# A change to a kernel

A Trainium2 kernel in Tile for eight cores. Each change is traced through the code before it is run; then its result is given, and at the end why.

## The inputs

From the reference program:

~~~python
kernel_name = 'mk_macaron_d1_jaxref_r8_24dc01'
~~~

The reference program's inputs, by name, type and shape, before any split over the cores:

~~~text
L0_attn_x: bfloat16 [4, 512, 128]
L0_attn_Wk: bfloat16 [128, 128]
L0_attn_Wq: bfloat16 [128, 128]
L0_attn_Wv: bfloat16 [128, 128]
L0_attn_Wa: bfloat16 [128, 128]
L0_attn_Wb: bfloat16 [128, 128]
L0_ffn_Wqkv: bfloat16 [6, 128, 3072]
L0_ffn_q_scale: bfloat16 [6, 64]
L0_ffn_k_scale: bfloat16 [6, 64]
L0_ffn_Wo: bfloat16 [6, 1024, 128]
L0_ffn_ln_g: bfloat16 [6, 128]
L0_ffn_ln_b: bfloat16 [6, 128]
L0_ffn_W1: bfloat16 [6, 128, 682]
L0_ffn_b1: bfloat16 [6, 682]
L0_ffn_W2: bfloat16 [6, 341, 128]
L0_ffn_b2: bfloat16 [6, 128]
~~~

## The kernel

This version passes the check below.

~~~python
import numpy as np
import ml_dtypes
import concourse.bass as bass
from concourse import mybir
BF = mybir.dt.bfloat16
F32 = mybir.dt.float32
AF = mybir.ActivationFunctionType
OP = mybir.AluOpType
AX = mybir.AxisListType
BFN = ml_dtypes.bfloat16
DEPTH = 6
NH = 34
MB = 162
EXP_SET = "natural_log_exp_and_others"
GELU_SET = "gelu_and_others"
GROUPS = [list(range(8))]
def input_shard_spec():
    return {"L0_attn_x": (("core_a", "core_b"), None, None)}
def _tables():
    half = np.arange(0, 64, 2, dtype=np.float64)
    inv_freq = 1.0 / 10000.0 ** (half / 64)
    base = (half + 0.4 * 64) / (1.4 * 64)
    def rot(pos, inv, mul):
        m = np.zeros((64, 64))
        th = pos * inv_freq
        sc = base ** (pos / 16.0)
        sc = (1.0 / sc if inv else sc) * mul
        i = np.arange(32)
        m[i, i] = np.cos(th) * sc
        m[i, i + 32] = -np.sin(th) * sc
        m[i + 32, i + 32] = np.cos(th) * sc
        m[i + 32, i] = np.sin(th) * sc
        out = np.zeros((128, 128))
        out[:64, :64] = m.T
        out[64:, 64:] = m.T
        return out
    rope = np.zeros((2, 128, 32, 128))
    for p in range(32):
        rope[0, :, p, :] = rot(p, False, 8.0)
        rope[1, :, p, :] = rot(p, True, 1.0)
    t = {"rope": rope.reshape(2, 128, 32 * 128).astype(BFN)}
    NEG = -1e30
    i = np.arange(32)[:, None]
    j = np.arange(32)[None, :]
    prev = np.where(j >= i, 0.0, NEG)
    own = np.where(j <= i, 0.0, NEG)
    ms = np.zeros((2, 128, 64))
    for par in range(2):
        for w in range(4):
            pv = np.full((32, 32), NEG) if (par == 0 and w == 0) else prev
            ms[par, w * 32:(w + 1) * 32, :32] = pv
            ms[par, w * 32:(w + 1) * 32, 32:] = own
    t["pt"] = ms.astype(BFN)
    t["flag"] = np.stack([np.zeros((128, 1)), np.ones((128, 1))]).astype(np.float32)
    sel = np.zeros((128, 8, 32))
    for b in range(8):
        for e in range(2):
            sel[e * 64:(e + 1) * 64, b, 2 * b + e] = 1.0
    selT = np.zeros((128, 2, 8, 128))
    for b in range(8):
        for e in range(2):
            selT[2 * b + e, 0, b, e * 64:(e + 1) * 64] = 1.0
            selT[32 + 2 * b + e, 1, b, e * 64:(e + 1) * 64] = 1.0
    oneh = np.zeros((128, 4, MB))
    for i in range(4):
        oneh[i, i, :] = 1.0
    cen = np.eye(128) - 1.0 / 128
    one = np.full((128, 128), 1.0 / 128)
    t["csta"] = np.concatenate([np.eye(128), cen, one, sel.reshape(128, 256), rot(-32, True, 1.0)], axis=1).astype(BFN)
    t["cstb"] = np.concatenate([selT.reshape(128, 2048), oneh.reshape(128, 4 * MB)], axis=1).astype(BFN)
    t["cstf"] = np.concatenate([np.eye(128), cen, one], axis=1).astype(np.float32)
    return t
def kernel(tc, ins, outs):
    nc = tc.nc
    out = outs[0]
    tb = {k: nc.inline_tensor(v, name="tbl_" + k) for k, v in _tables().items()}
    pid = nc.partition_id()
    par = pid % 2
    ACT, DVE, PE = mybir.EngineType.Activation, mybir.EngineType.DVE, mybir.EngineType.PE
    from contextlib import ExitStack
    with ExitStack() as es:
        cp = es.enter_context(tc.tile_pool(name="const", bufs=1))
        wk = es.enter_context(tc.tile_pool(name="work", bufs=2))
        st = es.enter_context(tc.tile_pool(name="state", bufs=2))
        ps = es.enter_context(tc.tile_pool(name="psb", bufs=3, space=bass.MemoryType.PSUM))
        pss = es.enter_context(tc.tile_pool(name="pss", bufs=2, space=bass.MemoryType.PSUM))
        def big():
            return ps.tile([128, 1024], F32, name="big")
        def sm():
            return pss.tile([128, 512], F32, name="sm")
        x_in = ins["L0_attn_x"]
        xr = x_in[0]
        xt = cp.tile([128, 2, 128], BF, name="xt")
        xh = cp.tile([NH, 128], BF, name="xh")
        csta = cp.tile([128, 128 * 4 + 256], BF, name="csta")
        cstb = cp.tile([128, 2048 + 4 * MB], BF, name="cstb")
        cstf = cp.tile([128, 384], F32, name="cstf")
        flag = cp.tile([128, 1], F32, name="flag")
        ptab0 = cp.tile([128, 64], BF, name="ptab0")
        ptab1 = cp.tile([128, 64], BF, name="ptab1")
        wp = es.enter_context(tc.tile_pool(name="wq", bufs=3))
        wq_tiles = []
        def load_wq(k):
            if k < 2 * DEPTH:
                t_ = wp.tile([128, 3072], BF, name="wqkv")
                nc.sync.dma_start(out=t_[:], in_=ins["L0_ffn_Wqkv"][k % DEPTH])
                wq_tiles.append(t_)
        rope = [cp.tile([128, 32, 128], BF, name=f"rope{i}") for i in range(2)]
        w1 = [cp.tile([128, 682], BF, name=f"w1_{l}") for l in range(DEPTH)]
        wo = [cp.tile([128, 8, 128], BF, name=f"wo{l}") for l in range(DEPTH)]
        w2 = [cp.tile([114, 3, 128], BF, name=f"w2_{l}") for l in range(DEPTH)]
        vrow = cp.tile([24, 128], BF, name="vrow")
        btab = cp.tile([128, DEPTH, 2, 128], BF, name="btab")
        b2t = cp.tile([128, DEPTH, 128], BF, name="b2t")
        nc.vector.memset(btab[:], 0.0)
        nc.vector.memset(b2t[:], 0.0)
        nc.sync.dma_start(out=xt[:], in_=xr[bass.ds(par * 256, 256), :].rearrange("(t p) d -> p t d", p=128))
        nc.sync.dma_start(out=xh[:], in_=xr[bass.ds(par * 222, NH), :])
        nc.sync.dma_start(out=csta[:], in_=tb["csta"][:])
        nc.scalar.dma_start(out=vrow[0:6, 0:64], in_=ins["L0_ffn_q_scale"][:, :])
        nc.scalar.dma_start(out=vrow[0:6, 64:128], in_=ins["L0_ffn_q_scale"][:, :])
        nc.scalar.dma_start(out=vrow[6:12, 0:64], in_=ins["L0_ffn_k_scale"][:, :])
        nc.scalar.dma_start(out=vrow[6:12, 64:128], in_=ins["L0_ffn_k_scale"][:, :])
        nc.scalar.dma_start(out=vrow[12:18, :], in_=ins["L0_ffn_ln_g"][:, :])
        nc.scalar.dma_start(out=vrow[18:24, :], in_=ins["L0_ffn_ln_b"][:, :])
        nc.sync.dma_start(out=cstf[:], in_=tb["cstf"][:])
        nc.sync.dma_start(out=flag[:], in_=tb["flag"][bass.ds(par, 1)].rearrange("o p c -> (o p) c"))
        load_wq(0)
        nc.sync.dma_start(out=cstb[:], in_=tb["cstb"][:])
        for i in (1, 0):
            nc.sync.dma_start(out=rope[i][:], in_=tb["rope"][i].rearrange("p (a b) -> p a b", b=128))
        nc.sync.dma_start(out=ptab0[:], in_=tb["pt"][bass.ds(par, 1)].rearrange("o p c -> (o p) c"))
        nc.sync.dma_start(out=ptab1[:], in_=tb["pt"][1])
        for i, r0 in enumerate((0, 114, 227)):
            nc.gpsimd.dma_start(out=btab[i:i + 1, :, :, 0:114], in_=ins["L0_ffn_b1"][:, :].rearrange("l (h f) -> l h f", h=2)[:, :, r0:r0 + 114].unsqueeze(0))
        nc.gpsimd.dma_start(out=b2t[3:4, :, :], in_=ins["L0_ffn_b2"][:, :].unsqueeze(0))
        load_wq(1)
        for l in range(DEPTH):
            nc.sync.dma_start(out=wo[l][:], in_=ins["L0_ffn_Wo"][l].rearrange("(b p) m -> p b m", p=128))
            nc.sync.dma_start(out=w1[l][:], in_=ins["L0_ffn_W1"][l])
            for i, r0 in enumerate((0, 114, 227)):
                nc.sync.dma_start(out=w2[l][:, i, :], in_=ins["L0_ffn_W2"][l][r0:r0 + 114, :])
        wat = {}
        for k in ("Wk", "Wq", "Wv", "Wa", "Wb"):
            wat[k] = cp.tile([128, 128], BF, name="at_" + k)
            nc.sync.dma_start(out=wat[k][:], in_=ins["L0_attn_" + k][:, :])
        ident = csta[:, 0:128]
        cen = csta[:, 128:256]
        onesd = csta[:, 256:384]
        shift = csta[:, 640:768]
        sel = csta[:, 384:640].rearrange("p (b m) -> p b m", b=8)
        selT = cstb[:, 0:2048].rearrange("p (k b m) -> p k b m", k=2, b=8)
        oneh = cstb[:, 2048:2048 + 4 * MB].rearrange("p (l m) -> p l m", l=4)
        identf = cstf[:, 0:128]
        cenf = cstf[:, 128:256]
        onesf = cstf[:, 256:384]
        epsn = cp.tile([128, 1], F32, name="epsn")
        nc.vector.memset(epsn[:], 1e-5)
        lnb8 = cp.tile([128, 1], F32, name="lnb8")
        nc.vector.memset(lnb8[:], float(8.0 * np.log(2.0)))
        rrt = [cp.tile([128, 160], BF, name=f"rr{t}") for t in range(2)]
        sqq1 = cp.tile([128, 8, 160], BF, name="sqq1")
        for t in range(2):
            nc.vector.memset(rrt[t][:], 0.0)
        nc.vector.memset(sqq1[:], 0.0)
        qsf = cp.tile([128, 2, DEPTH], F32, name="qsf")
        qinv = cp.tile([128, 2, DEPTH], F32, name="qinv")
        tmpq = cp.tile([128, 2, DEPTH], F32, name="tmpq")
        selq = cp.tile([128, 2, DEPTH, 8, 32], BF, name="selq")
        lng = cp.tile([128, 2, DEPTH], F32, name="lng")
        lnbz = cp.tile([128, DEPTH, 3, 32], BF, name="lnbz")
        nc.vector.memset(lnbz[:], 0.0)
        def prep_vec():
            vp = pss.tile([128, 1024], BF, name="smt", tag="sm")
            nc.tensor.transpose(vp[:, 0:24], vrow[:], ident[0:24, 0:24])
            nc.vector.tensor_copy(qsf[:].rearrange("p a l -> p (a l)"), vp[:, 0:12])
            nc.vector.tensor_copy(lng[:].rearrange("p a l -> p (a l)"), vp[:, 12:24])
            nc.vector.tensor_tensor(tmpq[:], qsf[:], qsf[:], OP.mult)
            nc.vector.tensor_scalar(tmpq[:], tmpq[:], float(2.0 ** -80), float(2.0 ** -39), OP.is_lt, OP.mult)
            nc.vector.tensor_tensor(qsf[:], qsf[:], tmpq[:], OP.add)
            nc.vector.tensor_tensor(tmpq[:], qsf[:], qsf[:], OP.mult)
            nc.vector.reciprocal(qinv[:], tmpq[:])
        def prep_lnb():
            for i in range(3):
                nc.vector.tensor_copy(lnbz[:, :, i, i], lng[:, 1, :])
        def prep_sel(l):
            for i in range(2):
                nc.vector.tensor_scalar(selq[:, i, l], sel, qinv[:, i, l:l + 1], None, OP.mult)
        def prep_ffn(l):
            bp = sm()
            for h in range(2):
                for i, r0 in enumerate((0, 114, 227)):
                    nc.tensor.matmul(bp[0:32, h * 128:h * 128 + 114], lnbz[:, l, i, :], w1[l][:, h * 341 + r0:h * 341 + r0 + 114], start=(i == 0), stop=(i == 2))
            bv = btab[0:3, l, :, 0:114]
            nc.vector.tensor_tensor(bv, bv, bp[0:3, 0:256].rearrange("p (h f) -> p h f", h=2)[:, :, 0:114], OP.add)
            nc.vector.tensor_scalar(w1[l][:], w1[l][:], lng[:, 0, l:l + 1], None, OP.mult)
            nc.vector.memset(w2[l][0:1, 2, :], 0.0)
        XF = cp.tile([128, 290], F32, name="XF")
        def load_x():
            tp = pss.tile([128, 1024], BF, name="smt", tag="sm")
            nc.tensor.transpose(tp[:, 0:NH], xh[:], ident[0:NH, 0:NH])
            nc.tensor.transpose(tp[:, NH:NH + 128], xt[:, 0, :], ident)
            nc.tensor.transpose(tp[:, NH + 128:NH + 256], xt[:, 1, :], ident)
            nc.vector.tensor_copy(XF[:], tp[:, 0:290])
        def rstd_of(var_ps, n, tag):
            pool = cp if tag == "m" else wk
            lv = pool.tile([128, n], F32, name="lv" + tag, tag="lv" + tag)
            nc.scalar.activation(lv[:], var_ps, AF.Ln, bias=epsn[:])
            rs = pool.tile([128, n], F32, name="rs" + tag, tag="rs" + tag)
            nc.scalar.activation(rs[:], lv[:], AF.Exp, scale=-0.5)
            return rs
        def ln_fm(dst, src, n, fill=None):
            xc = sm()
            vp = xc[:, 256:256 + n] if n <= 256 else sm()[:, 0:n]
            nc.tensor.matmul(xc[:, 0:n], cenf, src, start=True, stop=True)
            if fill:
                warm(*fill)
            sq = cp.tile([128, 290], F32, name="lnsq", tag="lnsq")
            nc.scalar.activation(sq[:, 0:n], xc[:, 0:n], AF.Square)
            nc.tensor.matmul(vp, onesf, sq[:, 0:n], start=True, stop=True)
            if fill:
                warm(*fill)
            lv = cp.tile([128, 290], F32, name="lvm", tag="lvm")
            nc.scalar.activation(lv[:, 0:n], vp, AF.Ln, bias=epsn[:])
            rs = cp.tile([128, 290], F32, name="rsm", tag="rsm")
            nc.scalar.activation(rs[:, 0:n], lv[:, 0:n], AF.Exp, scale=-0.5)
            nc.vector.tensor_tensor(dst, xc[:, 0:n], rs[:, 0:n], OP.mult)
        wf = {k: cp.tile([128, 128], F32, name="atf_" + k) for k in wat}
        t1 = cp.tile([128, 128], F32, name="t1")
        G = cp.tile([128, 128], F32, name="G")
        wbT = cp.tile([128, 128], F32, name="wbT")
        Hm = cp.tile([128, 128], BF, name="Hm")
        def prep_att(step):
            if step == 1:
                for k in wat:
                    nc.vector.tensor_copy(wf[k][:], wat[k][:])
                return
            p = sm()
            if step == 2:
                nc.tensor.matmul(p[:, 0:128], wf["Wa"][:], wf["Wq"][:], start=True, stop=True)
                nc.tensor.transpose(p[:, 128:256], wf["Wb"][:], identf)
                nc.vector.tensor_copy(t1[:], p[:, 0:128])
                nc.vector.tensor_copy(wbT[:], p[:, 128:256])
            elif step == 3:
                nc.tensor.matmul(p[:, 0:128], wf["Wk"][:], t1[:], start=True, stop=True)
                nc.tensor.matmul(p[:, 128:256], wf["Wv"][:], wbT[:], start=True, stop=True)
                nc.vector.tensor_copy(G[:], p[:, 0:128])
                nc.vector.tensor_copy(Hm[:], p[:, 128:256])
        def warm(dst, n):
            for _ in range(n):
                nc.tensor.matmul(dst, ident, cstb[:, 0:512], start=True, stop=True)
        class Tile_:
            def __init__(self, t, l, X, Xm, Xn, sh):
                self.hp, self.Ob = None, None
                self.t, self.l, self.X, self.Xm, self.Xn, self.sh = t, l, X, Xm, Xn, sh
                self.w = wq_tiles[sh["k"]]
                self.nk = 160 if t else 128
                self.k0 = 128 * t
                self.ko = 32 if t else 0
            def K(self):
                xs, rawk, w, l = self.sh["xs"], self.sh["rawk"], self.w, self.l
                pk = big()
                c0 = self.k0 + self.ko
                if self.t and self.l > 0:
                    warm(pk[:, 0:512], 1)
                for b in range(8):
                    nc.tensor.matmul(pk[:, b * 128:(b + 1) * 128], w[:, 1024 + b * 128:1024 + (b + 1) * 128], xs[:, c0:c0 + 128], start=True, stop=True)
                if self.t:
                    ph = sm()
                    for b in range(8):
                        nc.tensor.matmul(ph[:, b * 32:(b + 1) * 32], w[:, 1024 + b * 128:1024 + (b + 1) * 128], xs[:, 128:160], start=True, stop=True)
                nc.scalar.activation(rawk[:, :, c0:c0 + 128], pk[:].rearrange("p (b c) -> p b c", b=8), AF.Identity, scale=qsf[:, 1, l:l + 1])
                if self.t:
                    nc.vector.tensor_scalar(rawk[:, :, 128:160], ph[:, 0:256].rearrange("p (b c) -> p b c", b=8), qsf[:, 1, l:l + 1], None, OP.mult)
            def SK(self):
                rawk, sqk, l, nk = self.sh["rawk"], self.sh["sqk"], self.l, self.nk
                a, e = self.k0, self.k0 + nk
                nc.vector.tensor_tensor(sqk[:, :, a:e], rawk[:, :, a:e], rawk[:, :, a:e], OP.mult)
            def NK(self):
                rawk, sqk, l, nk = self.sh["rawk"], self.sh["sqk"], self.l, self.nk
                a, e = self.k0, self.k0 + nk
                self.n2 = sm()
                for b in range(8):
                    nc.tensor.matmul(self.n2[32:64, 0:nk], selq[:, 1, l, b, :], sqk[:, b, a:e], start=(b == 0), stop=(b == 7))
            def Q(self):
                xs, w, l = self.sh["xs"], self.w, self.l
                m0 = 32 + 128 * self.t
                p = big()
                for b in range(8):
                    nc.tensor.matmul(p[:, b * 128:(b + 1) * 128], w[:, b * 128:(b + 1) * 128], xs[:, m0:m0 + 128], start=True, stop=True)
                self.rawq = wk.tile([128, 8, 128], BF, name="rawq")
                nc.scalar.activation(self.rawq[:].rearrange("p b c -> p (b c)"), p[:], AF.Identity, scale=qsf[:, 0, l:l + 1])
            def SQ(self):
                l, nk, rawq = self.l, self.nk, self.rawq
                if self.t:
                    sqq = sqq1
                    nc.vector.tensor_tensor(sqq1[:, :, 32:160], rawq[:], rawq[:], OP.mult)
                else:
                    sqq = wk.tile([128, 8, 128], BF, name="sqq0", bufs=1)
                    nc.vector.tensor_tensor(sqq[:], rawq[:], rawq[:], OP.mult)
                self.sqq = sqq
            def NQ(self):
                l, nk, sqq = self.l, self.nk, self.sqq
                for b in range(8):
                    nc.tensor.matmul(self.n2[0:32, 0:nk], selq[:, 0, l, b, :], sqq[:, b, :], start=(b == 0), stop=(b == 7))
                self.nf = wk.tile([64, 160], F32, name="nf")
                nc.vector.tensor_scalar(self.nf[:, 0:nk], self.n2[0:64, 0:nk], 1e-24, None, OP.max)
            def NR(self):
                nk = self.nk
                lnn = wk.tile([64, 160], F32, name="lnn")
                nc.scalar.activation(lnn[:, 0:nk], self.nf[:, 0:nk], AF.Ln, scale=65536.0)
                nc.scalar.activation(rrt[self.t][0:64, 0:nk], lnn[:, 0:nk], AF.Exp, bias=lnb8[0:64], scale=-0.5)
            def VM(self, hh):
                if hh == 0:
                    self.v2 = wk.tile([128, 4, 512], BF, name="v2")
                    self.vp = {}
                xs, w = self.sh["xs"], self.w
                p = self.vp[hh] = big()
                for wl in (2 * hh, 2 * hh + 1):
                    g = 4 * self.t + wl
                    for e in range(2):
                        wv = w[:, 2048:3072].rearrange("p (b f) -> p b f", f=128)[:, :, e * 64:(e + 1) * 64]
                        nc.tensor.matmul(p[e * 64:(e + 1) * 64, (wl % 2) * 512:(wl % 2) * 512 + 512], xs[:, g * 32:g * 32 + 64], wv, start=True, stop=True)
            def VE(self, hh):
                nc.scalar.activation(self.v2[:, 2 * hh:2 * hh + 2, :], self.vp[hh][:].rearrange("p (a b) -> p a b", a=2), AF.Copy)
            def PF(self):
                if self.sh["k"] < DEPTH:
                    if self.l == 0:
                        prep_lnb()
                    prep_ffn(self.l)
                    if 1 <= self.l <= 3:
                        prep_att(self.l)
            def OW(self, n):
                if self.Ob is None:
                    self.Ob = big()
                warm(self.Ob[:, 0:512], n)
            def GA(self):
                self.hp = big()
            def GX(self, n):
                warm(self.hp[:, 0:512], n)
            def HK(self):
                rawk, rr = self.sh["rawk"], rrt[self.t]
                c0 = self.k0 + self.ko
                if self.t:
                    ph = sm()
                    for b in range(8):
                        nc.tensor.matmul(ph[:, b * 32:(b + 1) * 32], selT[:, 1, b, :], rr[:, 0:32], start=True, stop=True)
                    rh = rawk[:, :, 128:160]
                    nc.vector.tensor_tensor(rh, rh, ph[:, 0:256].rearrange("p (b c) -> p b c", b=8), OP.mult)
                p = big()
                for b in range(8):
                    nc.tensor.matmul(p[:, b * 128:(b + 1) * 128], selT[:, 1, b, :], rr[:, self.ko:self.ko + 128], start=True, stop=True)
                rk = rawk[:, :, c0:c0 + 128]
                nc.vector.tensor_tensor(rk, rk, p[:].rearrange("p (b c) -> p b c", b=8), OP.mult)
            def HQ(self):
                p = big()
                for b in range(8):
                    nc.tensor.matmul(p[:, b * 128:(b + 1) * 128], selT[:, 0, b, :], rrt[self.t][:, self.ko:self.ko + 128], start=True, stop=True)
                rq = self.rawq[:].rearrange("p b c -> p (b c)")
                nc.vector.tensor_tensor(rq, rq, p[:], OP.mult)
            def RO(self):
                KK, rw = self.sh["KK"], self.sh["rawk"][:].rearrange("p b (w i) -> p b w i", i=32)
                p = big()
                rv = rw.rearrange("p b w i -> p w b i")
                if self.t:
                    ph = sm()
                    for i in range(32):
                        dst = p[:, (i // 12) * 512 + (i % 12) * 40:(i // 12) * 512 + (i % 12) * 40 + 40] if i < 24 else ph[:, (i - 24) * 40:(i - 23) * 40]
                        nc.tensor.matmul(dst, rope[1][:, i, :], rv[:, 4:9, :, i], start=True, stop=True)
                    kv = KK[:, 1, 4:9].rearrange("p w b i -> p (w b) i")
                    nc.scalar.activation(kv[:, :, 0:24].rearrange("p c (h i) -> p c h i", h=2),
                                         p[:].rearrange("p (h x) -> p h x", h=2)[:, :, 0:480].rearrange("p h (i c) -> p c h i", c=40), AF.Copy)
                    nc.scalar.activation(kv[:, :, 24:32], ph[:, 0:320].rearrange("p (i c) -> p c i", c=40), AF.Copy)
                else:
                    warm(p[:, 0:512], 1)
                    for i in range(32):
                        nc.tensor.matmul(p[:, i * 32:(i + 1) * 32], rope[1][:, i, :], rv[:, 0:4, :, i], start=True, stop=True)
                    nc.scalar.activation(KK[:, 1, 0:4].rearrange("p w b i -> p (w b) i"), p[:].rearrange("p (i c) -> p c i", i=32), AF.Copy)
            def RP(self):
                KK, g0 = self.sh["KK"], 4 * self.t
                p = big()
                src = KK[:, 1, g0:g0 + 4].rearrange("p w b i -> p (w b i)")
                for h in range(2):
                    nc.tensor.matmul(p[:, h * 512:(h + 1) * 512], shift, src[:, h * 512:(h + 1) * 512], start=True, stop=True)
                nc.scalar.activation(KK[:, 0, g0 + 1:g0 + 5].rearrange("p w b i -> p (w b i)"), p[:], AF.Copy)
            def RQ(self):
                self.qq = wk.tile([128, 8, 4, 32], BF, name="qq")
                p = big()
                qw = self.rawq[:].rearrange("p b (w i) -> p b w i", i=32)
                for i in range(32):
                    nc.tensor.matmul(p[:, i * 32:(i + 1) * 32], rope[0][:, i, :], qw[:, :, :, i], start=True, stop=True)
                nc.scalar.activation(self.qq[:].rearrange("p b w i -> p (b w) i"), p[:].rearrange("p (i c) -> p c i", i=32), AF.Copy)
            def scores(self, last):
                mS = ptab1 if self.t else ptab0
                S = big()
                for e in range(2):
                    nc.tensor.matmul(S[:, e * 512:(e + 1) * 512].rearrange("p (b j) -> p b j", j=64), ident, mS[:].unsqueeze(1).to_broadcast([128, 8, 64]), start=True, stop=False)
                for b in range(8):
                    for wl in range(4):
                        for e in range(2):
                            r0 = e * 64
                            oc = e * 512 + b * 64
                            nc.tensor.matmul(S[wl * 32:wl * 32 + 32, oc:oc + 64].rearrange("p (a j) -> p a j", a=2), self.qq[r0:r0 + 64, b, wl, :], self.sh["KK"][r0:r0 + 64, :, 4 * self.t + wl + 1, b, :], start=False, stop=(last and b == 7))
                return S
            def S1(self):
                S = self.scores(True)
                self.nmax = wk.tile([128, 16], BF, name="nmax")
                nc.vector.tensor_reduce(self.nmax[:], S[:].rearrange("p (h j) -> p h j", j=64), AX.X, OP.max, negate=True)
            def S2(self):
                self.S = self.scores(False)
            def EX(self):
                S = self.S
                for e in range(2):
                    nc.tensor.matmul(S[:, e * 512:(e + 1) * 512].rearrange("p (b j) -> p b j", j=64), ident, self.nmax[:, e * 8:(e + 1) * 8].unsqueeze(2).to_broadcast([128, 8, 64]), start=False, stop=True)
                self.P = wk.tile([128, 2, 64, 8], BF, name="P")
                nc.scalar.activation(self.P[:].rearrange("p e j b -> p e b j"), S[:].rearrange("p (e b j) -> p e b j", e=2, j=64), AF.Exp)
            def SM(self):
                P = self.P
                den = wk.tile([128, 16], F32, name="den")
                rden = wk.tile([128, 16], BF, name="rden")
                nc.vector.tensor_reduce(den[:].rearrange("p (e b) -> p e b", e=2), P[:].rearrange("p e j b -> p e b j"), AX.X, OP.add)
                with nc.allow_low_precision("softmax row factor"):
                    nc.vector.reciprocal(rden[:], den[:])
                nc.vector.tensor_tensor(P[:], P[:], rden[:].rearrange("p (e b) -> p e b", e=2).unsqueeze(2).to_broadcast([128, 2, 64, 8]), OP.mult)
            def TR(self):
                pb = pss.tile([128, 8, 128], BF, name="smt", tag="sm")
                for b in range(8):
                    nc.tensor.transpose(pb[:, b, :], self.P[:].rearrange("p e j b -> p b (e j)")[:, b], ident)
                self.PT = wk.tile([128, 8, 128], BF, name="PT")
                nc.vector.tensor_copy(self.PT[:], pb[:])
            def O(self):
                O = self.Ob if self.Ob is not None else big()
                Ov = O[:].rearrange("p (b c) -> p b c", b=8)
                for wl in range(4):
                    for b in range(8):
                        for e in range(2):
                            r0 = e * 64
                            nc.tensor.matmul(Ov[r0:r0 + 64, b, wl * 32:wl * 32 + 32], self.v2[r0:r0 + 64, wl, b * 64:(b + 1) * 64], self.PT[r0:r0 + 64, b, wl * 32:wl * 32 + 32], start=True, stop=True)
                self.Os = wk.tile([128, 8, 128], BF, name="Os")
                nc.scalar.activation(self.Os[:], Ov, AF.Copy)
            def W(self):
                wop = sm()
                for b in range(8):
                    nc.tensor.matmul(wop[:, 0:128], wo[self.l][:, b, :], self.Os[:, b, :], start=(b == 0), stop=(b == 7))
                X, Xm, a0 = self.X, self.Xm, NH + 128 * self.t
                if self.t == 0:
                    xs2 = self.xs2
                    nc.vector.tensor_tensor(xs2[0:64, 33:161], X[0:64, a0:a0 + 128], wop[0:64, 0:128], OP.add)
                    nc.vector.tensor_tensor(xs2[64:128, 34:162], X[64:128, a0:a0 + 128], wop[64:128, 0:128], OP.add)
                self.wop = wop
                if self.t == 1:
                    self.WX()
            def WX(self):
                a0 = NH + 128 * self.t
                nc.vector.tensor_tensor(self.Xm[:, a0:a0 + 128], self.X[:, a0:a0 + 128], self.wop[:, 0:128], OP.add)
            def XC(self):
                every = st.tile([128, 8, NH], F32, name="every")
                with tc.collective(replica_groups=GROUPS, shared_outs=[every[:]], sems=1) as cc:
                    (recv,) = cc.sems
                    inc = cc.remote_dma_broadcast_einops(every[:], self.Xm[:, 256:290], remote_sem=recv, repeat="R p f -> S p R f")
                    cc.wait_inc(recv, inc, acquire=[every[:]])
                self.sh["every"] = every
            def LC(self):
                t, Xm = self.t, self.Xm
                T, m = (129, 127) if t else (-33, MB)
                xs2 = self.xs2 = wk.tile([128, m], BF, name=f"xs2{t}", bufs=1)
                if t:
                    nc.vector.tensor_copy(xs2[0:64, :], Xm[0:64, T + NH:T + NH + m])
                    nc.scalar.activation(xs2[64:128, :], Xm[64:128, T + NH - 1:T + NH - 1 + m], AF.Copy)
                else:
                    nc.vector.tensor_scalar(Xm[:, 0:NH], self.sh["every"][:, bass.ds((pid // 2) * 2, 1), :].rearrange("p o f -> p (o f)"), flag[:], None, OP.mult)
                    nc.vector.tensor_copy(xs2[0:64, 0:33], Xm[0:64, 1:NH])
                    nc.vector.tensor_copy(xs2[64:128, 0:NH], Xm[64:128, 0:NH])
                    nc.vector.tensor_copy(xs2[0:64, 161:162], Xm[0:64, 162:163])
            def LM(self):
                t, xs2 = self.t, self.xs2
                m = 127 if t else MB
                xc = sm()
                nc.tensor.matmul(xc[:, 0:m], cen, xs2[:], start=True, stop=True)
                lsq = wk.tile([128, m], BF, name=f"lsq{t}", bufs=1)
                nc.scalar.activation(lsq[:], xc[:, 0:m], AF.Square)
                self.lsq, self.xc = lsq, xc
            def LV(self):
                t, lsq = self.t, self.lsq
                m = 127 if t else MB
                vp = self.xc[:, 256:256 + m]
                nc.tensor.matmul(vp, onesd, lsq[:], start=True, stop=True)
                self.rs = rstd_of(vp, m, f"t{t}")
            def LB(self):
                t, rs, xc = self.t, self.rs, self.xc
                m = 127 if t else MB
                self.xn = wk.tile([128, m], BF, name=f"xn{t}", bufs=1)
                nc.vector.tensor_tensor(self.xn[:], xc[:, 0:m], rs[:], OP.mult)
            def GB(self):
                t, l = self.t, self.l
                m = 127 if t else MB
                hp = self.hp = self.hp if self.hp is not None else big()
                for half in (1, 0):
                    nc.tensor.matmul(hp[0:114, half * 512:half * 512 + 3 * m].rearrange("p (i m) -> p i m", i=3), btab[:, l, half, 0:114], oneh[:, 0:3, 0:m], start=True, stop=False)
            def GW(self):
                t, l, hp = self.t, self.l, self.hp
                m = 127 if t else MB
                for half in (1, 0):
                    for i in range(3):
                        f0 = (0, 114, 227)[i] + 341 * half
                        nc.tensor.matmul(hp[0:114, half * 512 + i * m: half * 512 + (i + 1) * m], w1[l][:, f0:f0 + 114], self.xn[:], start=False, stop=(i == 2))
            def GV(self):
                m = 127 if self.t else MB
                self.va = wk.tile([114, 3 * m], BF, name=f"va{self.t}", bufs=1)
                nc.vector.tensor_copy(self.va[:], self.hp[0:114, 0:3 * m])
            def GG(self):
                t, l, hp = self.t, self.l, self.hp
                m = 127 if t else MB
                gl = wk.tile([114, 3 * m], BF, name=f"gl{t}", bufs=1)
                nc.scalar.activation(gl[:], hp[0:114, 512:512 + 3 * m], AF.Gelu)
                self.hh = wk.tile([114, 3, m], BF, name=f"hh{t}", bufs=1)
                nc.vector.tensor_tensor(self.hh[:].rearrange("p a b -> p (a b)"), self.va[:] if t else hp[0:114, 0:3 * m], gl[:], OP.mult)
            def Y(self, nwarm):
                t, l = self.t, self.l
                m = 127 if t else MB
                self.yp = yp = sm()
                warm(yp[:], nwarm)
                nc.tensor.matmul(yp[:, 0:m], b2t[:, l, :], oneh[:, 3, 0:m], start=True, stop=False)
                for i in range(3):
                    nc.tensor.matmul(yp[:, 0:m], w2[l][:, i, :], self.hh[:, i, :], start=False, stop=(i == 2))
            def YX(self, xs):
                Xm, yp = self.Xm, self.yp
                if self.t:
                    nc.vector.tensor_tensor(xs[0:64, 161:288], Xm[0:64, 163:290], yp[0:64, 0:127], OP.add)
                    nc.vector.tensor_tensor(xs[64:128, 162:288], Xm[64:128, 163:289], yp[64:128, 0:126], OP.add)
                else:
                    nc.vector.tensor_tensor(xs[0:64, 128:161], Xm[0:64, 130:163], yp[0:64, 129:162], OP.add)
                    nc.vector.tensor_tensor(xs[64:128, 128:162], Xm[64:128, 129:163], yp[64:128, 128:162], OP.add)
            def YA(self):
                Xm, Xn, yp = self.Xm, self.Xn, self.yp
                if self.t == 0:
                    nc.vector.tensor_tensor(Xn[:, NH:NH + 129], Xm[:, NH:NH + 129], yp[:, 33:162], OP.add)
                else:
                    nc.vector.tensor_tensor(Xn[:, 163:290], Xm[:, 163:290], yp[:, 0:127], OP.add)
            def YH(self):
                nc.vector.scalar_tensor_tensor(self.Xn[:, 1:NH], self.yp[:, 0:33], flag[:], self.Xm[:, 1:NH], OP.mult, OP.add)
        def warm_sm(n):
            p = sm()
            warm(p[:], n)
        ORDER = ("K1 Q1 SK1 K0 SQ1 SK0 Q0 NK1 NQ1 VM01 VM11 NR1 VE01 VE11 NK0 SQ0 HK1 NQ0 HQ1 NR0 RO1 HK0 RQ1 RP1 HQ0 "
                 "S11 RO0 S21 EX1 PF0 RQ0 RP0 SM1 VM00 VE00 S10 S20 TR1 EX0 VM10 VE10 O1 OW30 SM0 W1 OW10 XC1 LC1 TR0 LM1 OW10 LV1 LB1 O0 "
                 "GB1 GW1 GV1 LC0 W0").split()
        def vsplit(s_):
            name, t = s_[:-1], int(s_[-1])
            if name[-1].isdigit() and name[0] in "VOG":
                return name[:-1], t, (int(name[-1]),)
            return name, t, ()
        def run_pass(X, base):
            def mk_xs(X):
                xs = st.tile([128, 288], BF, name="xs")
                nc.vector.tensor_copy(xs[0:64, 128:288], X[0:64, 130:290])
                nc.scalar.activation(xs[64:128, 128:288], X[64:128, 129:289], AF.Copy)
                return xs
            def mk_xs2(xs, X):
                nc.vector.tensor_copy(xs[0:64, 0:128], X[0:64, 2:130])
                nc.vector.tensor_copy(xs[64:128, 0:128], X[64:128, 1:129])
            xs = mk_xs(X)
            mk_xs2(xs, X)
            for l in range(DEPTH):
                load_wq(base + l + 2)
                Xm = st.tile([128, 290], F32, name="Xm")
                Xn = st.tile([128, 290], F32, name="Xn")
                sh = {"k": base + l, "xs": xs, "KK": st.tile([128, 2, 9, 8, 32], BF, name="KK", bufs=1), "rawk": st.tile([128, 8, 288], BF, name="rawk"), "sqk": st.tile([128, 8, 288], BF, name="sqk", bufs=1)}
                if base == 0 and l == 0:
                    prep_sel(l)
                T = [Tile_(t, l, X, Xm, Xn, sh) for t in range(2)]
                for n_, s_ in enumerate(ORDER):
                    nm_, t_, ar_ = vsplit(s_)
                    getattr(T[t_], nm_)(*ar_)
                    if n_ == 0:
                        if base == 0 and l > 0:
                            prep_sel(l)
                T[0].LM()
                T[0].WX()
                T[0].GB()
                T[0].LV()
                nc.scalar.preload_act_table_set(GELU_SET)
                T[0].LB()
                warm_sm(2)
                T[0].GW()
                T[1].GG()
                T[0].GG()
                nc.scalar.preload_act_table_set(EXP_SET)
                T[1].Y(3)
                T[0].Y(0)
                X = Xn
                if l < DEPTH - 1:
                    xs = st.tile([128, 288], BF, name="xs")
                    T[1].YX(xs)
                    T[0].YX(xs)
                T[1].YA()
                T[0].YA()
                T[0].YH()
                if l < DEPTH - 1:
                    mk_xs2(xs, X)
            return X
        nc.scalar.preload_act_table_set(EXP_SET)
        with tc.manual_schedule(engines={ACT, DVE, PE}):
            X0 = cp.tile([128, 290], F32, name="X0")
            load_x()
            prep_vec()
            ln_fm(X0[:], XF[:], 290)
            nc.vector.tensor_scalar(X0[:, 0:NH], X0[:, 0:NH], flag[:], None, OP.mult)
            Y = run_pass(X0, 0)
            XX = cp.tile([128, 512], F32, name="XX")
            X1 = XX[:, 0:256]
            nc.vector.scalar_tensor_tensor(X1, Y[:, NH:290], 0.5, XF[:, NH:290], OP.mult, OP.add)
            XA = cp.tile([128, 8, 256], F32, name="XA", tag="ga")
            with tc.collective(replica_groups=GROUPS, shared_outs=[XA[:]], sems=1) as cc:
                (recv,) = cc.sems
                inc = cc.remote_dma_broadcast_einops(XA[:], X1, remote_sem=recv, repeat="R p f -> S p R f")
                cc.wait_inc(recv, inc, acquire=[XA[:]])
            LF = cp.tile([128, 512], F32, name="LF")
            LB = cp.tile([128, 512], BF, name="LB")
            Z = cp.tile([128, 512], F32, name="Z")
            U = cp.tile([128, 4, 128], BF, name="U")
            E, W_ = big(), big()
            warm(W_[:, 0:512], 2)
            QT = ((128, 128, NH + 128), (0, 128, NH), (478, NH, 0))
            for i in range(2):
                cs = slice(256 * i, 256 * i + 256)
                if i == 1:
                    nc.vector.tensor_copy(XX[:, cs], XA[:, bass.ds((pid // 2) * 2 + (1 - par), 1), :].rearrange("p o f -> p (o f)"))
                ln_fm(LF[:, cs], XX[:, cs], 256, (W_[:, 0:512], 2 + i))
                warm(W_[:, 0:512], 2 * i)
                zp = sm()
                nc.tensor.matmul(zp[:, 0:256], G[:], LF[:, cs], start=True, stop=True)
                nc.scalar.activation(LB[:, cs], LF[:, cs], AF.Copy)
                up = sm()
                for kt in range(2):
                    nc.tensor.matmul(up[:, kt * 128:(kt + 1) * 128], LB[:, (2 * i + kt) * 128:(2 * i + kt + 1) * 128], Hm[:], start=True, stop=True)
                nc.vector.tensor_copy(Z[:, cs], zp[:, 0:256])
                nc.scalar.activation(U[:, 2 * i:2 * i + 2, :], up[:, 0:256].rearrange("p (a b) -> p a b", a=2), AF.Copy)
                for j, (c0, nq, xo) in enumerate(QT[0:2 + i]):
                    if j < 2:
                        nc.tensor.matmul(E[:, j * 512 + 256 * i:j * 512 + 256 * i + 256], LF[:, c0:c0 + nq], Z[:, cs], start=True, stop=True)
                    else:
                        nc.tensor.matmul(W_[0:nq, 512:1024], LF[:, c0:c0 + nq], Z[:], start=True, stop=True)
                if i == 0:
                    warm(W_[:, 0:512], 2)
            X2 = cp.tile([128, 290], F32, name="X2")
            X3 = cp.tile([128, 290], F32, name="X3")
            es, mxs, Pms, sms, rcs, Pns, tps, Pts = [], [], [], [], [], [], [], []
            for j, (c0, nq, xo) in enumerate(QT):
                es.append((E[:, 0:512], E[:, 512:1024], W_[:, 512:1024])[j])
            for j, (c0, nq, xo) in enumerate(QT):
                mx = cp.tile([128, 1], F32, name=f"mx{j}")
                nc.vector.tensor_reduce(mx[0:nq], es[j][0:nq, :], AX.X, OP.max, negate=True)
                Pm = cp.tile([128, 512], BF, name=f"Pm{j}")
                sm_ = cp.tile([128, 1], F32, name=f"sm_{j}")
                nc.scalar.activation(Pm[0:nq, :], es[j][0:nq, :], AF.Exp, bias=mx[0:nq], accum_out=sm_[0:nq])
                Pms.append(Pm)
                sms.append(sm_)
            def m_norm(j):
                nq = QT[j][1]
                rc = cp.tile([128, 1], F32, name=f"rc{j}")
                nc.vector.reciprocal(rc[0:nq], sms[j][0:nq])
                Pn = cp.tile([128, 512], BF, name=f"Pn{j}")
                nc.vector.tensor_scalar(Pn[0:nq, :], Pms[j][0:nq, :], rc[0:nq], None, OP.mult)
                Pns.append(Pn)
            def m_tr(j):
                nq = QT[j][1]
                tpp = pss.tile([128, 1024], BF, name="smt", tag="sm")
                for kt in range(4):
                    nc.tensor.transpose(tpp[:, kt * nq:(kt + 1) * nq], Pns[j][0:nq, kt * 128:(kt + 1) * 128], ident[0:nq, 0:nq])
                Pt = cp.tile([128, 4, 128], BF, name=f"Pt{j}")
                src = tpp[:, 0:4 * nq].rearrange("p (a b) -> p a b", a=4)
                if j == 1:
                    nc.scalar.activation(Pt[:, :, 0:nq], src, AF.Copy)
                else:
                    nc.vector.tensor_copy(Pt[:, :, 0:nq], src)
                Pts.append(Pt)
            def m_av(j):
                c0, nq, xo = QT[j]
                av = sm()
                for kt in range(4):
                    nc.tensor.matmul(av[:, 0:nq], U[:, kt, :], Pts[j][:, kt, 0:nq], start=(kt == 0), stop=(kt == 3))
                nc.vector.tensor_tensor(X2[:, xo:xo + nq], XX[:, c0:c0 + nq], av[:, 0:nq], OP.add)
            m_norm(0)
            m_tr(0)
            m_norm(1)
            m_tr(1)
            m_norm(2)
            m_av(0)
            m_tr(2)
            m_av(1)
            m_av(2)
            ln_fm(X3[:], X2[:], 290, (E[:, 0:512], 2))
            nc.vector.tensor_scalar(X3[:, 0:NH], X3[:, 0:NH], flag[:], None, OP.mult)
            Y2 = run_pass(X3, DEPTH)
            X4 = cp.tile([128, 256], F32, name="X4")
            nc.vector.scalar_tensor_tensor(X4[:], Y2[:, NH:290], 0.5, X2[:, NH:290], OP.mult, OP.add)
            p = sm()
            x4v = X4[:].rearrange("d (p t) -> d t p", t=2)
            nc.tensor.transpose(p[:, 0:128], x4v[:, 0, :], identf)
            nc.tensor.transpose(p[:, 128:256], x4v[:, 1, :], identf)
            mine = cp.tile([128, 256], BF, name="mine")
            nc.vector.tensor_copy(mine[:], p[:, 0:256])
            allo = cp.tile([128, 8, 256], BF, name="allo", tag="ga")
            with tc.collective(replica_groups=GROUPS, shared_outs=[allo[:]], sems=1) as cc:
                (recv,) = cc.sems
                inc = cc.remote_dma_broadcast_einops(allo[:], mine[:], remote_sem=recv, repeat="R p f -> S p R f")
                cc.wait_inc(recv, inc, acquire=[allo[:]])
            for r in range(4):
                ov = out[r].rearrange("(c p t) d -> p c t d", c=2, t=2)
                nc.sync.dma_start(out=ov, in_=allo[:, 2 * r:2 * r + 2, :].rearrange("p c (t d) -> p c t d", t=2))
~~~

## The check

Each version is built for the chip and then run in the instruction-level simulator with its race detector on. The run must end, and the outputs must be finite and agree with the reference within bounds. A version can fail by a data race, a semaphore race, a deadlock, NaN or inf, wrong values, a read of memory that it has not written, or a refusal by the build. The simulator fills memory that was never written with NaN and refuses most reads of bytes that still belong to an earlier tile. Tile gives a tile its slot at its first write; tiles of one tag take their slots in the order in which the code first writes them, while other ready work may be reordered; a deadlock over slots is found when the kernel is built. The race detector takes semaphore waits and drains, with what follows from them, as order. Queue order serves between TensorE's matmuls and transposes, except in the row-tile case below; on another engine it does not order a compute instruction's write after an earlier compute instruction's read, whatever the distance. It also counts as data races, when nothing orders them, two engines on one PSUM bank and 32-partition quadrant, reads included; two matmuls from different row tiles of one tiling mode into one bank and quadrant; and two Pool instructions in which different Q7 cores both read or both write the same 16 partitions, the cores being counted from each operand's start partition. A wait on an engine's compute instruction covers its earlier compute instructions. Most reads of SBUF or PSUM bytes last written under another tensor's name are refused, padding included.

## Change 1, to the kernel above

~~~diff
--- before.py
+++ after.py
@@ -338,44 +338,57 @@
                 self.hp = big()
             def GX(self, n):
                 warm(self.hp[:, 0:512], n)
-            def HK(self):
-                rawk, rr = self.sh["rawk"], rrt[self.t]
-                c0 = self.k0 + self.ko
-                if self.t:
+            def RK(self):
+                rr, t = rrt[self.t], self.t
+                self.rks = wk.tile([128, 5, 8, 32], BF, name="rks")
+                if t:
                     ph = sm()
                     for b in range(8):
                         nc.tensor.matmul(ph[:, b * 32:(b + 1) * 32], selT[:, 1, b, :], rr[:, 0:32], start=True, stop=True)
-                    rh = rawk[:, :, 128:160]
-                    nc.vector.tensor_tensor(rh, rh, ph[:, 0:256].rearrange("p (b c) -> p b c", b=8), OP.mult)
                 p = big()
                 for b in range(8):
                     nc.tensor.matmul(p[:, b * 128:(b + 1) * 128], selT[:, 1, b, :], rr[:, self.ko:self.ko + 128], start=True, stop=True)
-                rk = rawk[:, :, c0:c0 + 128]
-                nc.vector.tensor_tensor(rk, rk, p[:].rearrange("p (b c) -> p b c", b=8), OP.mult)
-            def HQ(self):
+                if t:
+                    nc.scalar.activation(self.rks[:, 0].rearrange("p b i -> p (b i)"), ph[:, 0:256], AF.Copy)
+                nc.scalar.activation(self.rks[:, t:t + 4].rearrange("p w b i -> p b w i"), p[:].rearrange("p (b w i) -> p b w i", b=8, w=4), AF.Copy)
+            def QR(self):
                 p = big()
                 for b in range(8):
                     nc.tensor.matmul(p[:, b * 128:(b + 1) * 128], selT[:, 0, b, :], rrt[self.t][:, self.ko:self.ko + 128], start=True, stop=True)
-                rq = self.rawq[:].rearrange("p b c -> p (b c)")
-                nc.vector.tensor_tensor(rq, rq, p[:], OP.mult)
+                self.rqs = wk.tile([128, 1024], BF, name="rqs")
+                nc.scalar.activation(self.rqs[:], p[:], AF.Copy)
             def RO(self):
-                KK, rw = self.sh["KK"], self.sh["rawk"][:].rearrange("p b (w i) -> p b w i", i=32)
-                p = big()
-                rv = rw.rearrange("p b w i -> p w b i")
+                rv = self.sh["rawk"][:].rearrange("p b (w i) -> p w b i", i=32)
+                p = self.rop = big()
                 if self.t:
-                    ph = sm()
+                    ph = self.roh = sm()
                     for i in range(32):
                         dst = p[:, (i // 12) * 512 + (i % 12) * 40:(i // 12) * 512 + (i % 12) * 40 + 40] if i < 24 else ph[:, (i - 24) * 40:(i - 23) * 40]
                         nc.tensor.matmul(dst, rope[1][:, i, :], rv[:, 4:9, :, i], start=True, stop=True)
-                    kv = KK[:, 1, 4:9].rearrange("p w b i -> p (w b) i")
-                    nc.scalar.activation(kv[:, :, 0:24].rearrange("p c (h i) -> p c h i", h=2),
-                                         p[:].rearrange("p (h x) -> p h x", h=2)[:, :, 0:480].rearrange("p h (i c) -> p c h i", c=40), AF.Copy)
-                    nc.scalar.activation(kv[:, :, 24:32], ph[:, 0:320].rearrange("p (i c) -> p c i", c=40), AF.Copy)
                 else:
-                    warm(p[:, 0:512], 1)
                     for i in range(32):
                         nc.tensor.matmul(p[:, i * 32:(i + 1) * 32], rope[1][:, i, :], rv[:, 0:4, :, i], start=True, stop=True)
-                    nc.scalar.activation(KK[:, 1, 0:4].rearrange("p w b i -> p (w b) i"), p[:].rearrange("p (i c) -> p c i", i=32), AF.Copy)
+            def OE(self):
+                KK, p = self.sh["KK"], self.rop
+                if self.t:
+                    kv = KK[:, 1, 4:9].rearrange("p w b i -> p (w b) i")
+                    rv = self.rks[:].rearrange("p w b i -> p (w b) i")
+                    nc.vector.tensor_tensor(kv[:, :, 0:24].rearrange("p c (h i) -> p c h i", h=2),
+                                            p[:].rearrange("p (h x) -> p h x", h=2)[:, :, 0:480].rearrange("p h (i c) -> p c h i", c=40),
+                                            rv[:, :, 0:24].rearrange("p c (h i) -> p c h i", h=2), OP.mult)
+                    nc.vector.tensor_tensor(kv[:, :, 24:32], self.roh[:, 0:320].rearrange("p (i c) -> p c i", c=40), rv[:, :, 24:32], OP.mult)
+                else:
+                    nc.vector.tensor_tensor(KK[:, 1, 0:4].rearrange("p w b i -> p (w b) i"), p[:].rearrange("p (i c) -> p c i", i=32),
+                                            self.rks[:, 0:4].rearrange("p w b i -> p (w b) i"), OP.mult)
+            def RQ(self):
+                p = self.rqp = big()
+                qw = self.rawq[:].rearrange("p b (w i) -> p b w i", i=32)
+                for i in range(32):
+                    nc.tensor.matmul(p[:, i * 32:(i + 1) * 32], rope[0][:, i, :], qw[:, :, :, i], start=True, stop=True)
+            def QE(self):
+                self.qq = wk.tile([128, 8, 4, 32], BF, name="qq")
+                nc.vector.tensor_tensor(self.qq[:].rearrange("p b w i -> p (b w) i"), self.rqp[:].rearrange("p (i c) -> p c i", i=32),
+                                        self.rqs[:].rearrange("p (c i) -> p c i", i=32), OP.mult)
             def RP(self):
                 KK, g0 = self.sh["KK"], 4 * self.t
                 p = big()
@@ -383,13 +396,6 @@
                 for h in range(2):
                     nc.tensor.matmul(p[:, h * 512:(h + 1) * 512], shift, src[:, h * 512:(h + 1) * 512], start=True, stop=True)
                 nc.scalar.activation(KK[:, 0, g0 + 1:g0 + 5].rearrange("p w b i -> p (w b i)"), p[:], AF.Copy)
-            def RQ(self):
-                self.qq = wk.tile([128, 8, 4, 32], BF, name="qq")
-                p = big()
-                qw = self.rawq[:].rearrange("p b (w i) -> p b w i", i=32)
-                for i in range(32):
-                    nc.tensor.matmul(p[:, i * 32:(i + 1) * 32], rope[0][:, i, :], qw[:, :, :, i], start=True, stop=True)
-                nc.scalar.activation(self.qq[:].rearrange("p b w i -> p (b w) i"), p[:].rearrange("p (i c) -> p c i", i=32), AF.Copy)
             def scores(self, last):
                 mS = ptab1 if self.t else ptab0
                 S = big()
@@ -542,8 +548,8 @@
         def warm_sm(n):
             p = sm()
             warm(p[:], n)
-        ORDER = ("K1 Q1 SK1 K0 SQ1 SK0 Q0 NK1 NQ1 VM01 VM11 NR1 VE01 VE11 NK0 SQ0 HK1 NQ0 HQ1 NR0 RO1 HK0 RQ1 RP1 HQ0 "
-                 "S11 RO0 S21 EX1 PF0 RQ0 RP0 SM1 VM00 VE00 S10 S20 TR1 EX0 VM10 VE10 O1 OW30 SM0 W1 OW10 XC1 LC1 TR0 LM1 OW10 LV1 LB1 O0 "
+        ORDER = ("K1 Q1 SK1 K0 SQ1 SK0 Q0 NK1 NQ1 RO1 VM01 NR1 VE01 SQ0 RK1 RQ1 NK0 QR1 OE1 NQ0 NR0 RP1 QE1 RK0 RO0 "
+                 "S11 QR0 OE0 S21 RQ0 EX1 PF0 QE0 RP0 SM1 VM11 VE11 VM00 VE00 S10 S20 TR1 EX0 VM10 VE10 O1 OW30 SM0 W1 OW10 XC1 LC1 TR0 LM1 OW10 LV1 LB1 O0 "
                  "GB1 GW1 GV1 LC0 W0").split()
         def vsplit(s_):
             name, t = s_[:-1], int(s_[-1])
~~~

### Trace

1. The diff in order:
   - HK is replaced by RK. It spreads `rrt` into a `big` PSUM tile (plus an `sm` when t=1), and ScalarE copies that to the new SBUF tag `rks` [128,5,8,32] BF. `rawk` is no longer scaled in place.
   - HQ is replaced by QR, a copy into the new tag `rqs` [128,1024] BF.
   - RO loses its ACT evacuation and one `warm`. It keeps `self.rop`/`self.roh` in PSUM, and the new OE multiplies them by `rks` into `KK[:,1]` on VectorE.
   - RQ is split: `self.rqp` stays in PSUM, and QE multiplies it by `rqs` into `qq`.
   - ORDER is rewritten. VM11/VE11 move after SM1, and SQ0 moves before RK1.

2. Does scaling after the rotation give the same value? `rope` is block-diagonal, as `out[:64,:64]` and `out[64:,64:]` are the only filled blocks. `selT` spreads one factor over `e*64:(e+1)*64`, which is the same block. The factor is therefore constant over the 64 rows that the rotation mixes, and the two commute. Each `rr` value is bf16 and is selected by a 1.0, so the bf16 copy is exact. One intermediate rounding disappears. Values are kept.

3. K layout for t=0. Matmul i writes `p[:, i*32:(i+1)*32]` from `rv[:, 0:4, :, i]`, so column c = w*8+b. RK0 reads `rr[:,0:128]` into p column b*128+w*32+i and stores it through "p w b i -> p b w i" in `rks[:,0:4]`. OE0 reads `rks[:, 0:4]` as "(w b) i". For w=3, b=7, i=31 both operands sit at c=31, i=31. They match.

4. K layout for t=1. The halo `rr[:,0:32]` goes to `rks[:,0]`, and `rr[:,32:160]` goes to `rks[:,1:5]`. RO1 reads windows 4..8 of `rawk`, with c = (w-4)*8+b and 40 columns. i=0..11 fill bank 0 columns 0..479, i=12..23 fill 512..991, and i=24..31 fill `ph` 0..319. OE1 reads `[:, :, 0:480]` and `ph[:, 0:320]`, so columns 480..511 and 992..1023, unwritten, are not read. For t=0 `rks[:,4]` is unwritten and OE0 stops at 4. No NaN read.

5. Q layout. `qw[:, :, :, i]` gives c = b*4+w. `rqs` column b*128+w*32+i equals c*32+i, and QE views it as "(c i)". `qq` is viewed as "(b w) i". They match.

6. Operand legality. Each new VectorE `tensor_tensor` has one PSUM input and one SBUF input and writes bf16 to SBUF. The Trainium skill's PSUM page allows at most one PSUM tensor input, which holds. The widest pattern is c,h,i: three free dimensions, fitting the three 3-D patterns of this instruction. The ScalarE copies have b,w,i, also three.

7. Do the longer-lived `big` tiles run out of three slots? The walk in issue order is:
   - RO1 takes rop1, held until OE1. VM01 is freed by VE01 and RK1's p by its ACT copy.
   - RQ1 takes rqp1, and QR1 takes the third slot, freed by ACT.
   - OE1 frees rop1. RP1 is freed by ACT, and QE1 frees rqp1.
   - RK0 is freed by ACT, and RO0 holds rop0.
   - S11's S is freed by the DVE reduce, and QR0 uses the third slot, freed by ACT.
   - OE0 frees rop0. S21 holds S and RQ0 holds rqp0. EX1 frees S, QE0 frees rqp0, then RP0 follows.

   At most three are live, and each release precedes the next need on its engine's list: the DVE order is S11 reduce, then OE0. After RP0, VM11 and VM00 are evacuated at once. S10 is freed by its reduce. S20 is held to EX0, then VM10 and O1 follow. No cycle.

8. The `sm` slots (two). n2 of tile 1 is freed in NQ1's `nf`. roh is held until OE1. RK1's `ph` takes the other slot and is freed by ACT. NK0's n2 takes that slot and is held to NQ0. RK0 and RO0 use no `sm`. PF0 comes after NQ0, so both slots are free. ACT reaches RK1's copy after VE01 and NR1, whose producers precede RK1 on PE. No cycle.

9. Does placing RQ0 between S21 and EX1 disturb the open accumulation in S? EX adds with `start=False`, relying on written bits. RQ0's `start=True` clears only the banks of its own `big` slot, and S is still live, so the slots differ. This closes. The removed `warm` in RO0 was overwritten by single `start=True` matmuls covering all 1024 columns, so nothing depended on it.

10. Data order. SK1/SK0 square raw `rawk`, now never modified. RQ reads raw `rawq` after its Q. OE1 writes `KK[:,1,4:9]` before RP1 reads `KK[:,1,4:8]`, and OE0 comes before RP0. S11 follows QE1 and RP1; S10 follows QE0 and RP0. Tile 0 reads `KK[:,1,4]`, written by OE1. O1 follows VE11. `vsplit` gives "QR","QE","RK","OE" no arguments, and "VM11" gives (1,). All methods exist.

11. Reuse across layers. `rks` and `rqs` have two slots and two tiles per layer, each last read by OE or QE. The next layer's ACT write into a slot is a slot reuse after a DVE read, and Tile puts that wait in. `KK` has one slot; its first writer is now DVE in OE1, again behind the previous tile's release.

12. SBUF space: growth is 2*2560 + 2*2048 = 9216 bytes per partition. Totals with 32-byte padding:
    - The const and wq tiles come to 126528. The large parts are wq 18432, rope 16384, wo 12288, w1 8256, the `ga` tag 8192, selq 6144 and Pm/Pn/Pt 9216.
    - The work pool before the change is 44384.
    - The state pool is 31104: KK 9216, rawk 9216, sqk 4608, Xm/Xn 4736, every 2176, xs 1152.

    The sum is 202016, and after the change 211232. The Trainium skill's SBUF page gives 224-16 = 208 KiB, which is 212992. It fits with 1760 bytes left, unless a hidden reservation exists; none is printed.

13. PSUM collisions. OE, QE and the ACT copies read tiles whose banks no other live tile shares, since a `big` is two whole banks and an `sm` one. PE's concurrent writes go to other slots. For n2, NK0 and NQ0 are both TensorE, and DVE reads afterwards through a tracked dependency.

14. Weighing: no fault was found in layout, slots, order or legality. The riskiest new access is OE1 reading rop1/roh long after RO1. It is closed by the slot count in steps 7 and 8 and by the matching c,h,i views. The thin spot is the SBUF margin. The forecast is that the version passes.

Verdict before the run: it passes the check (chance of passing: 84 in 100).

### Result

The version passed the check.

## Why change 1 passed

A near version deadlocked:

~~~text
concourse.bass_interp.DeadlockException: Deadlock detected!
Tile sm_417 (needed by I-418, InstMatmult from kernel.py::347) is waiting for a slot of tag 'sm' (without tag= or offset=, a tile's tag is its name) of pool 'pss' (bufs=2); all of that tag's slots are held by sm_362, sm_405.
Tile wqkv_1194 (needed by I-1195, InstDMACopy from kernel.py::106) is waiting for a slot of tag 'wqkv' (without tag= or offset=, a tile's tag is its name) of pool 'wq' (bufs=3); all of that tag's slots are held by wqkv_163, wqkv_174, wqkv_278.
If the tiles on a line above must be live at the same time, raise bufs= for their tag or give some of them another tag.
[cut]
~~~

From that version to this one:

~~~diff
--- before.py
+++ after.py
@@ -549,5 +549,5 @@
             p = sm()
             warm(p[:], n)
-        ORDER = ("K1 Q1 SK1 K0 SQ1 SK0 Q0 NK1 NQ1 RO1 VM01 NR1 VE01 NK0 SQ0 RK1 NQ0 RQ1 NR0 QR1 OE1 RP1 QE1 RK0 RO0 "
+        ORDER = ("K1 Q1 SK1 K0 SQ1 SK0 Q0 NK1 NQ1 RO1 VM01 NR1 VE01 SQ0 RK1 RQ1 NK0 QR1 OE1 NQ0 NR0 RP1 QE1 RK0 RO0 "
                  "S11 QR0 OE0 S21 RQ0 EX1 PF0 QE0 RP0 SM1 VM11 VE11 VM00 VE00 S10 S20 TR1 EX0 VM10 VE10 O1 OW30 SM0 W1 OW10 XC1 LC1 TR0 LM1 OW10 LV1 LB1 O0 "
                  "GB1 GW1 GV1 LC0 W0").split()
~~~

The place where this could break is the `sm` tag of pool `pss`, with two slots. `RO` at t=1 now keeps `self.roh = sm()` until `OE` reads it, and `OE` also needs `rks`, which `RK` fills through another `ph = sm()`.

In the near version the order was `RO1 VM01 NR1 VE01 NK0 SQ0 RK1 NQ0`. `roh` held one slot and `self.n2` of tile 0, from `NK0`, held the other. `n2` is released only after `NQ0` reads it into `nf`, and `NQ0` came after `RK1`. `roh` is released only by `OE1`, which waits for `RK1`. So `RK1`'s `ph` could never get a slot.

The message fits: sm_417 is needed by a matmul at the line of `RK`'s `ph` matmul, and sm_362 and sm_405 hold both slots, likely `roh` and tile 0's `n2`. The waiting `wqkv` load is a consequence, since its slots belong to layers that cannot finish.

Here the order is `SQ0 RK1 RQ1 NK0 QR1 OE1 NQ0`. `ph` takes the free slot, ScalarE's copy to `rks` frees it, then `n2` takes it. The kernel before the change had `NK0 SQ0 HK1` too, but there `RO1` came after `HK1` and held no slot. That tiles of one tag get slots in code order comes from the check's text; what keeps `NQ0` behind the waiting `RK1` is TensorE's issue order, which `tc.manual_schedule(engines={ACT, DVE, PE})` fixes to the written one in this kernel.

On a chip. No chip run of this version is shown, and a pass in the simulator leaves that open.

The trace in hindsight. The forecast was right, and step 8 decided it: `roh` plus one short-lived tile at a time fits two slots. Its count is what the near version violates. Step 1, "SQ0 moves before RK1": SQ0 already preceded HK1; the deciding move is RK1 ahead of NK0. Step 6, "The ScalarE copies have b,w,i": only RK's wide copy does; the `rks[:, 0]` copy and QR's copy are flat, so legality still holds. Step 12's sum recounts exactly: 126528 + 44384 + 31104 + 9216 = 211232, leaving about 1,600 bytes. The pass settles its doubt about a hidden reservation as far as the build goes. Step 7's three-slot walk for `big` holds as well.

To carry over. When a reordering keeps a PSUM tile live until a later step, list every tile of its tag live at each point of the issue order, and check that each step needed for its release that must first get a slot of that same tag can get one: a slot that is free, or that is freed by steps that do not come after it or wait for it.
